# A change to a kernel

A Trainium2 kernel in Tile for eight cores. Each change is traced through the code before it is run; then its result is given, and at the end why.

## The inputs

From the reference program:

~~~python
kernel_name = 'mk_sandwich_d2_jaxref_r8_121982'
~~~

The reference program's inputs, by name, type and shape, before any split over the cores:

~~~text
L0_attn_X: bfloat16 [2, 1024, 128]
L0_attn_W_qkv: bfloat16 [128, 3072]
L0_attn_W_out: bfloat16 [1024, 128]
L0_ffn_norm_weight: bfloat16 [128]
L0_ffn_router_w: bfloat16 [8, 128]
L0_ffn_sw1: bfloat16 [128, 512]
L0_ffn_sb1: bfloat16 [512]
L0_ffn_sw2: bfloat16 [512, 128]
L0_ffn_sb2: bfloat16 [128]
L0_ffn_ew1: bfloat16 [8, 128, 512]
L0_ffn_eb1: bfloat16 [8, 512]
L0_ffn_ew2: bfloat16 [8, 512, 128]
L0_ffn_eb2: bfloat16 [8, 128]
L1_attn_Wq: bfloat16 [2048, 128]
L1_attn_Wk: bfloat16 [2048, 128]
L1_attn_Wv: bfloat16 [2048, 128]
L1_attn_Wo: bfloat16 [128, 2048]
L1_attn_lambda_q1: bfloat16 [8, 128]
L1_attn_lambda_k1: bfloat16 [8, 128]
L1_attn_lambda_q2: bfloat16 [8, 128]
L1_attn_lambda_k2: bfloat16 [8, 128]
L1_attn_rms_scale: bfloat16 [256]
L1_ffn_w1_w: bfloat16 [512, 128]
L1_ffn_w1_s: bfloat16 [512]
L1_ffn_w2_w: bfloat16 [512, 128]
L1_ffn_w2_s: bfloat16 [512]
L1_ffn_h1_w: bfloat16 [512, 512]
L1_ffn_h1_s: bfloat16 [512]
L1_ffn_h2_w: bfloat16 [512, 512]
L1_ffn_h2_s: bfloat16 [512]
L1_ffn_w3_w: bfloat16 [128, 512]
L1_ffn_w3_s: bfloat16 [128]
~~~

## The kernel

This version passes the check below. Parts that the changes do not touch are left out, as marked.

~~~python
import math
import concourse.bass as bass
from concourse import mybir
from concourse.masks import make_identity
AF = mybir.ActivationFunctionType
ALU = mybir.AluOpType
AX = mybir.AxisListType.X
ENG = mybir.EngineType
BF, F16, F32, I32, U32 = (
    mybir.dt.bfloat16,
    mybir.dt.float16,
    mybir.dt.float32,
    mybir.dt.int32,
    mybir.dt.uint32,
# ... lines 15 to 32 left out
    return spec
class Clock:
    def __init__(self):
# ... lines 36 to 51 stand in the diff
            return 500.0 if n <= 64 else 150 + 1.1 * n
        n = max([n] + [i.free_size() for i in ins if not i.dtype == BF])
        return 70 + (1.05 if wide else 0.55) * n + 60 * sum(1 for i in ins if i.free_size() == 1)
    def see(self, e, name, a, kw):
        aps = [v for v in a if isinstance(v, bass.AP)]
        out = kw.get("out")
        if out is None:
# ... lines 59 to 61 left out
        ins = aps + [v for k, v in kw.items() if isinstance(v, bass.AP) and k not in ("out", "accum_out")]
        outs = [out] + ([kw["accum_out"]] if kw.get("accum_out") is not None else [])
# ... lines 64 to 78 left out
        self.mark = max(self.mark, end + lat)
# ... lines 80 to 87 left out
            return r
        return call
class Stream:
# ... lines 91 to 96 stand in the diff
    V, S, G, T = Engine(ck, "D", nc.vector), Engine(ck, "A", nc.scalar), Engine(ck, "G", nc.gpsimd), Engine(ck, "P", nc.tensor)
    out = outs[0]
    with (
        tc.tile_pool(name="cst", bufs=1) as cst,
        tc.tile_pool(name="ps", bufs=1, space=bass.MemoryType.PSUM) as ps,
    ):
        cur = {}
        bank = {}
        def free_at(tag):
            n = bank.get(tag, [None])[0]
            return max(ck.w.get(n, 0.0), ck.r.get(n, 0.0))
        def ptile(tag, shape, dt=F32):
            n = 2 if tag == "S" else 1
            t = ps.tile(shape, dt, name="ps" + tag, tag=tag, bufs=n)
            q = bank.setdefault(tag, [])
            if len(q) == n:
                ck.r[t[:].name] = free_at(tag)
                q.pop(0)
            q.append(t[:].name)
            return t
        def wk(shape, dt, name, **kw):
            return cur["wk"].tile(shape, dt, name=name, **kw)
# ... lines 119 to 131 left out
        G.memset(rows[:], 0.0)
# ... lines 133 to 179 left out
        id32 = cst.tile([128, 128], F32, name="id32")
        make_identity(nc, id32[:])
        ones32 = cst.tile([128, 128], F32, name="ones32")
# ... lines 183 to 187 left out
        mhalf = cst.tile([128, 8], F32, name="mhalf")
        G.memset(mhalf[:], -0.5)
        onesb = cst.tile([128, 1], BF, name="onesb")
# ... lines 191 to 195 left out
        for r in range(2):
            G.memset(cbt[r][:, 8:9], 1.0)
        idb = cst.tile([128, 128], BF, name="idb")
        idh = cst.tile([128, 128], F16, name="idh")
        V.tensor_copy(idb[:], id32[:])
        V.tensor_copy(idh[:], id32[:])
        ident = {F32: id32, BF: idb, F16: idh}
# ... lines 203 to 214 left out
        held = {}
        side_tags = ["A", "B"]
        timed = [False]
        slots = [False]
        def now():
            return ck.t["P"]
        def acq(*tags):
            while True:
                free = [t for t in tags if not held.get(t) and (not timed[0] or free_at(t) <= now() + 150)]
                if free:
                    t = min(free, key=free_at)
                    held[t] = True
                    return t
                yield POLL
        def rel(t):
            held[t] = False
        def run(g):
            while True:
                try:
                    next(g)
                except StopIteration as e:
                    return e.value
        side = []
        def add(gen, prio, low=False):
            side.append(Stream(gen, prio, low))
            side.sort(key=lambda x: x.prio)
        def pump(lo=-1, hi=99):
            for x in list(side):
                if not lo <= x.prio <= hi or x.gate > now() + 50 or ck.t["D"] > now() + (500 if x.low else 2500):
                    continue
                ck.mark = 0.0
                print("STEP %d %s"%(now(), x.gen.gi_code.co_name))
                try:
                    y = next(x.gen)
                except StopIteration:
                    side.remove(x)
# ... lines 251 to 259 stand in the diff
                return True
            return False
        def wait_for(cond):
            n = 0
            while not cond():
                if not pump():
                    ck.t["P"] += 50
                    n += 1
                    assert n < 20000, [(x.gen.gi_code.co_name, x.gate, now()) for x in side]
        def fill(end, slack, urgent=900):
            first = True
            while first or now() + 300 < end + slack:
                if pump():
                    first = False
                elif now() + 50 < end:
                    ck.t["P"] += 50
                else:
                    break
            while now() + 300 < end + urgent and pump(0, 1.5):
                pass
        def evac(dst, src):
            if timed[0] and not slots[0] and ck.t["A"] < ck.t["D"] + 100:
                S.copy(dst, src)
            else:
                V.tensor_copy(dst, src)
        def exchange(dst, src, pattern, kind):
            with tc.collective(replica_groups=GROUPS, shared_outs=[dst[:]], sems=1) as cc:
                (recv,) = cc.sems
                inc = cc.remote_dma_broadcast_einops(dst[:], src, remote_sem=recv, **{kind: pattern})
                cc.wait_inc(recv, inc, acquire=[dst[:]])
            ck.t["G"] = max(ck.t["G"], ck.w.get(src.name, 0.0)) + 300
            ck.w[dst[:].name] = ck.t["G"] + 3300
        def network(safe):
            D0 = F32 if safe else F16
            D1 = F32 if safe else BF
            sfx = "s" if safe else "f"
            NW = 514 if safe else 520
            def guard():
                sq = wk([128, 384], BF, "sq", bufs=1)
                acc = wk([128, 2], F32, "sqacc")
                S.activation(sq[:], W[:], AF.Square, accum_out=acc[:, 0:1])
                S.activation(sq[:, 0:128], Wo0[:], AF.Square, accum_out=acc[:, 1:2])
                pg = ptile("E", [128, 2, 128])
                for i in range(2):
                    T.matmul(pg[:, i, :], lhsT=W[:, i:384:3], rhs=W[:, i:384:3], start=True, stop=True)
                yield
                gr = wk([128, 2, 128], BF, "gr", bufs=1)
                V.tensor_tensor(out=gr[:], in0=pg[:], in1=bd[:].unsqueeze(1).to_broadcast([128, 2, 128]), op=ALU.mult)
                pf = ptile("B", [128, 2])
                T.matmul(pf[:], lhsT=ones32[:], rhs=acc[:], start=True, stop=True)
                pm = ptile("O", [128, 2, 128])
                T.matmul(pm[:, 0, :], lhsT=gr[:, 0, :], rhs=gr[:, 1, :], start=True, stop=True)
                T.matmul(pm[:, 1, :], lhsT=gr[:, 1, :], rhs=gr[:, 0, :], start=True, stop=True)
# ... lines 313 to 324 left out
                pt = ptile("B", [128, 2])
# ... lines 326 to 351 left out
            xc = [st([128, 128], F32, "xc", tag="xc%d" % b) for b in range(2)]
            mu = [st([128, 2], F32, "mu", tag="mu%d" % b) for b in range(2)]
# ... lines 354 to 360 left out
            def norm0(b, half, fast):
                sl = slice(4 * half, 4 * half + 4)
                cs = range(4 * half, 4 * half + 4)
                s6 = wk([128, 4, 6], F32, "s6")
                rs = wk([128, 4], F32, "rs0", bufs=2)
                ve = wk([128, 4], F32, "ve0")
# ... lines 367 to 386 left out
            def flip0(b, half, h, tag, eng):
                pt = ptile(tag, [128, 4, 128], D0)
# ... lines 389 to 448 left out
            def safe_probs(score, scale):
# ... lines 450 to 455 left out
                V.tensor_scalar(out=nm[:], in0=m[:], scalar1=-scale, scalar2=0.0, op0=ALU.mult, op1=ALU.add)
# ... lines 457 to 459 left out
                for n in range(2):
                    pt = ptile("A", [128, 4, 128])
                    for c in range(4):
                        T.transpose(pt[:, c, :], e[:, 4 * n + c, :], id32[:])
                    V.tensor_copy(pT[:, 4 * n : 4 * n + 4, :], pt[:])
                return pT
            snd, rcv = [None, None], [None, None]
            def send_tile(b):
                snd[b] = st([128, 8, 128], D0, "snd", tag="snds" if safe else "snd%d" % b)
            def normalize(Os):
                On = wk([128, 4, 128], D0, "On", tag="On" + sfx)
# ... lines 471 to 473 left out
                for j in range(2):
                    V.tensor_tensor(out=On[:, :, 64 * j : 64 * j + 64], in0=Os[j][:, :, 0:64], in1=rl[:, j, :].unsqueeze(2).to_broadcast([128, 4, 64]), op=ALU.mult)
                return On
            def post0(b, qh, On):
                t = yield from acq(*side_tags)
                pt = ptile(t, [128, 4, 128], D0)
                for g in range(4):
                    T.transpose(pt[:, g, :], On[:, g, :], ident[D0][:])
                OT = wk([128, 4, 128], D0, "OT", tag="OT" + sfx)
                V.tensor_copy(OT[:], pt[:])
                rel(t)
                yield
                t = yield from acq(*side_tags)
                po = ptile(t, [128, 4, 128])
                for g in range(4):
                    T.matmul(po[:, g, :], lhsT=OT[:, g, :], rhs=Wod[:], start=True, stop=True)
                if qh == 0:
                    send_tile(b)
                V.tensor_copy(snd[b][:, 4 * qh : 4 * qh + 4, :], po[:])
                rel(t)
                if qh == 1:
                    rcv[b] = st([128, 8, 128], D0, "rcv", tag="rcvs" if safe else "rcv%d" % b)
                    exchange(rcv[b], snd[b][:], "R p S f -> S p R f", "rearrange")
            def l0_safe(b):
                for qh in range(2):
                    Os = [ptile("OE"[j], [128, 4, 65]) for j in range(2)]
                    for j in range(2):
                        hs = slice(64 * j, 64 * j + 64)
                        for g in range(4):
                            pT = safe_probs(lambda s, n: T.matmul(s[:, n, :], lhsT=QT[b][hs, 4 * qh + g, :], rhs=KT[b][hs, 4 * n : 4 * n + 4, :], start=True, stop=True), SC0)
                            for c in range(8):
# ... lines 505 to 548 stand in the diff
            for b in range(2):
                src1[b] = st([128, 258], D1, "src1", tag="src1%d" % b)
# ... lines 551 to 566 stand in the diff
                V.tensor_scalar(out=nT[:], in0=pn[:], scalar1=vec[:, 36:37], scalar2=0.0, op0=ALU.mult, op1=ALU.add)
                rel(t)
# ... lines 569 to 575 stand in the diff
                    T.matmul(pl[:], lhsT=nT[:], rhs=vec[:, 37:45], start=True, stop=True)
                    z = wk([128, 8], F32, "z", tag="z%d" % b, bufs=1)
                    V.tensor_scalar(out=z[:], in0=pl[:], scalar1=-1.0, scalar2=80.0, op0=ALU.mult, op1=ALU.min)
                    rel(t)
# ... lines 580 to 589 left out
                    V.max_index(out=ix[:], in_max=mx[:], in_values=pr[:])
                    sm = wk([128, 1], F32, "sm", tag="sm%d" % b, bufs=1)
                    V.tensor_scalar(out=sm[:], in0=mx[:, 0:1], scalar1=mx[:, 1:2], scalar2=1e-6, op0=ALU.add, op1=ALU.add)
# ... lines 593 to 612 stand in the diff
                    yield from router()
                te = yield from acq(*reversed(side_tags))
# ... lines 615 to 621 stand in the diff
                    for c in range(4):
                        T.matmul(ph[:, c, :], lhsT=ew1[:, e, c * 128 : (c + 1) * 128], rhs=nTb[:], start=True, stop=e not in PE_BIAS)
                        if e in PE_BIAS:
                            T.matmul(ph[:, c, :], lhsT=rows[0:36, :], rhs=idb[0:36, 4 * e + c : 4 * e + c + 1].to_broadcast([36, 128]), start=False, stop=True)
                    hb = wk([128, 4, 128], BF, "hb", tag="hb%d" % (0 if not timed[0] else b), bufs=4)
                    if e in PE_BIAS and timed[0] and (not slots[0] or ck.t["A"] < ck.t["D"] - 1500):
                        S.activation(hb[:], ph[:], AF.Relu)
                    elif e in PE_BIAS:
                        V.tensor_scalar(out=hb[:], in0=ph[:], scalar1=0.0, scalar2=0.0, op0=ALU.max, op1=ALU.add)
                    else:
                        V.tensor_tensor(out=hb[:], in0=ph[:], in1=nb1[:, 4 * e : 4 * e + 4].unsqueeze(2).to_broadcast([128, 4, 128]), op=ALU.max)
                    hbs[e] = hb
                    rel(t)
                def w2(e):
                    for c in range(4):
                        T.matmul(eo[:, e % 4, :], lhsT=hbs[e][:, c, :], rhs=ew2[:, e, c, :], start=(c == 0), stop=(c == 3 and e < 8))
                    if e == 8:
                        T.matmul(eo[:, 0, :], lhsT=cT[:], rhs=cbias[:], start=False, stop=True)
                def fold(e):
                    na = wk([128, 128], F32, "facc", tag="facc%d" % b, bufs=3)
                    if e == 0:
                        V.tensor_scalar(out=na[:], in0=eo[:, 0, :], scalar1=cb[:, 0:1], scalar2=0.0, op0=ALU.mult, op1=ALU.add)
                    else:
                        V.scalar_tensor_tensor(out=na[:], in0=eo[:, e % 4, :], scalar=cb[:, e : e + 1], in1=acc[0][:], op0=ALU.mult, op1=ALU.add)
                    acc[0] = na
                done = [0]
                def folds(n):
# ... lines 649 to 687 stand in the diff
                for mq in range(4):
                    t = yield from acq(*side_tags)
                    pq = ptile(t, [128, 4, 128])
                    for i in range(4):
                        m = 4 * mq + i
                        T.matmul(pq[:, i, :], lhsT=com["t"][:, m // 2, (m % 2) * 128 : (m % 2) * 128 + 128], rhs=src1[b][:, 130:258], start=True, stop=True)
                    qt = st([128, 4, 128], D1, "q1", tag="q1%d%s" % (mq, "s" if safe else "%d" % b))
                    evac(qt[:], pq[:])
                    Q1[b][mq] = qt
                    rel(t)
# ... lines 698 to 703 left out
            def l1_exp(i, s):
                b, o, c = i // 16, i // 8 % 2, i % 8
                pt = cur["pp"].tile([128, 8, 128], BF, name="P", tag="P", bufs=20)
# ... lines 707 to 713 stand in the diff
                    tu = yield from (acq("O", "E") if slots[0] or safe else acq("O", "E", "A", "B"))
                    U = ptile(tu, [128, 2, 129])
                    for i in range(2):
                        if safe:
                            qm = Q1[b][h // 2][:, (2 * h + i) % 4, :]
                            pT = safe_probs(lambda s, n: [T.matmul(s[:, n, 128 * k : 128 * k + 128], lhsT=qm, rhs=ag[b][:, 4 * n + k, 130:258], start=True, stop=True) for k in range(4)], SC1)
                        for c in range(8):
# ... lines 721 to 782 stand in the diff
                yield
                ta = yield from acq(*side_tags)
# ... lines 785 to 791 left out
                V.scalar_tensor_tensor(out=gg[:], in0=th[:], scalar=1.0, in1=pa[:], op0=ALU.add, op1=ALU.mult)
                rel(ta)
                t = yield from acq(*side_tags)
# ... lines 795 to 798 left out
                hb = wk([128, 4, 128], BF, "hb1", tag="hb1%d" % b, bufs=1)
                V.scalar_tensor_tensor(out=hb[:], in0=gg[:], scalar=0.5, in1=pc[:], op0=ALU.mult, op1=ALU.mult)
                rel(t)
                return hb
            def ffn1_b(b, hb):
                for wT in (h1T, h2T):
                    t = yield from acq(*side_tags)
                    pa = ptile(t, [128, 4, 128])
                    for oc in range(4):
                        for ic in range(4):
                            T.matmul(pa[:, oc, :], lhsT=wT[:, ic, oc * 128 : (oc + 1) * 128], rhs=hb[:, ic, :], start=(ic == 0), stop=(ic == 3))
                    hb = wk([128, 4, 128], BF, "hb2", tag="hb2%d" % b)
                    S.activation(hb[:], pa[:], AF.Gelu)
                    rel(t)
                    yield
                t = yield from acq(*side_tags)
# ... lines 815 to 825 stand in the diff
                cs = st([128, NW], D1, "cs")
                if safe:
# ... lines 828 to 836 left out
                t = yield from acq(*side_tags)
                pw = ptile(t, [128, 2, 128], D1)
                for e in range(2):
                    T.transpose(pw[:, e, :], wo[:, e * 128 : (e + 1) * 128], ident[D1][:])
                rsc = wk([128, 2], F32, "rsc")
                V.tensor_scalar(out=rsc[:], in0=vec[:, 62:64], scalar1=1.0 - LAMBDA_INIT, scalar2=0.0, op0=ALU.mult, op1=ALU.add)
                woT = wk([128, 2, 128], D1, "woT", tag="woT" + sfx, bufs=1)
                V.tensor_tensor(out=woT[:], in0=pw[:], in1=rsc[:].unsqueeze(2).to_broadcast([128, 2, 128]), op=ALU.mult)
                rel(t)
                yield
                t = yield from acq(*side_tags)
# ... lines 848 to 856 left out
                V.tensor_tensor(out=ll[:], in0=vec[:, 64:68:2], in1=vec[:, 65:68:2], op=ALU.mult)
                if safe:
                    V.tensor_copy(cs[:, 0:256], pa[:, 0:2, :].rearrange("p a b -> p (a b)"))
                    G.memset(cs[:, 513:514], 0.0)
# ... lines 861 to 863 left out
                rel(t)
                yield
                t = yield from acq(*side_tags)
                pl = ptile(t, [128, 2])
                T.matmul(pl[:], lhsT=ones32[:], rhs=ll[:], start=True, stop=True)
                le = wk([128, 2], F32, "le")
                V.tensor_scalar(out=le[:], in0=pl[:], scalar1=38.0, scalar2=0.0, op0=ALU.min, op1=ALU.add)
                rel(t)
# ... lines 872 to 875 left out
                tail = cs[:, 512:514] if safe else cs[:, 512:516].bitcast(F32)
                V.tensor_scalar(out=tail[:, 0:1], in0=ex[:, 0:1], scalar1=ex[:, 1:2], scalar2=LAMBDA_INIT, op0=ALU.subtract, op1=ALU.add)
                if not safe:
                    t = yield from acq(*side_tags)
                    pn = ptile(t, [128, 2, 128])
# ... lines 881 to 899 left out
                    pt = ptile(t, [128, 2])
# ... lines 901 to 914 left out
                tails = com["t"][:, :, 512:514] if safe else com["t"][:, :, 512:516].bitcast(F32)
                V.tensor_copy(lam[:], tails[:, :, 0])
                com["lam"] = lam
                if not safe:
                    oks = wk([128, 8], F32, "oks")
                    V.tensor_copy(oks[:], tails[:, :, 1])
# ... lines 921 to 923 left out
                    t = yield from acq(*side_tags)
                    pt = ptile(t, [128, 2])
                    T.matmul(pt[0:1, 0:1], lhsT=om[:], rhs=ones32[:, 0:1], start=True, stop=True)
                    V.tensor_scalar(out=fi[:], in0=pt[0:1, 0:1], scalar1=127.5, scalar2=0.0, op0=ALU.is_lt, op1=ALU.add)
                    rel(t)
            def prep_vec():
                t = yield from acq(*side_tags)
                pv = ptile(t, [128, 128], BF)
                T.transpose(pv[:], rows[:], idb[:])
                V.tensor_copy(vec[:], pv[:, 0:68])
                V.tensor_copy(vecb[:], pv[:, 0:36])
                V.tensor_scalar(out=nb1[:], in0=vec[:, 0:36], scalar1=-1.0, scalar2=0.0, op0=ALU.mult, op1=ALU.add)
                rel(t)
                yield
            def prep_ffn0():
                z = wk([128, 36, 9], BF, "zb", bufs=1)
                G.memset(z[:], 0.0)
                es = [e for e in range(9) if e not in PE_BIAS]
                for e in es:
                    G.tensor_copy(z[:, 4 * e : 4 * e + 4, e], vecb[:, 4 * e : 4 * e + 4])
                yield ew2
                t = yield from acq(*side_tags)
                pb = ptile(t, [128, 128])
                for e in es:
                    for c in range(4):
                        T.matmul(pb[0:9, :], lhsT=z[:, 4 * e + c, :], rhs=ew2[:, e, c, :], start=(e == es[0] and c == 0), stop=(e == es[-1] and c == 3))
                V.tensor_tensor(out=cbias[:], in0=pb[0:9, :], in1=b2[:], op=ALU.add)
                rel(t)
                cbdone["done"] = True
                return
                yield
            def prep_ffn1():
                dg = cur["st"].tile([128, 17, 128], BF, name="dg")
                for k in range(0, 17, 4):
                    yield
                    n = min(4, 17 - k)
                    V.tensor_tensor(out=dg[:, k : k + n, :], in0=idb[:].unsqueeze(1).to_broadcast([128, n, 128]), in1=vec[:, 45 + k : 45 + k + n].unsqueeze(2).to_broadcast([128, n, 128]), op=ALU.mult)
                yield w3n
                jobs = []
                for n, k0, dst in ((w1n, 0, w1T), (w2n, 4, w2T)):
                    jobs.append(([n[:, c, :] for c in range(4)], [k0 + c for c in range(4)], dst[:].rearrange("p (a b) -> p a b", a=4)))
                for n, k0, dst in ((h1n, 8, h1T), (h2n, 12, h2T)):
                    for oc in range(4):
                        jobs.append(([n[:, oc, 128 * c : 128 * c + 128] for c in range(4)], [k0 + oc] * 4, dst[:, :, oc * 128 : (oc + 1) * 128]))
                jobs.append(([w3n[:, 128 * c : 128 * c + 128] for c in range(4)], [16] * 4, w3T[:]))
                for blocks, ks, dst in jobs:
                    t = yield from acq(*side_tags)
                    pt = ptile(t, [128, 4, 128])
                    for c in range(4):
# ... lines 973 to 979 stand in the diff
                for b in range(2):
                    run(head_late(b)) if b else (head(b), proj(b, 0, 1, QT[b], gam[:], "A", "v"), own(b))
                    l0_safe(b)
                    if b == 0:
                        run(prep_l1())
                    run(ffn0(b))
# ... lines 986 to 992 stand in the diff
            timed[0] = True
            for t, at in ((x[0], 2.6), (W, 2.8), (Wo0, 2.9), (x[1], 3.5), (rows, 10), (wq1, 17), (wk1, 17.5), (wv1, 18), (wo1, 18.5), (ew2, 24), (b2, 25), (ew1, 27), (w1n, 28), (w2n, 28), (h1n, 28), (h2n, 28), (w3n, 28.5)):
                ck.w[t[:].name] = at * 1000.0
            def prep():
# ... lines 997 to 1003 stand in the diff
                rel(t)
                yield
# ... lines 1006 to 1016 left out
            def l0_values(i):
# ... lines 1018 to 1023 left out
                ck.t["P"] += 109
                if c == 7:
                    return normalize(Os[0])
            def post(i, On):
                b, qh = i // 16, i // 8 % 2
                yield On
                yield from post0(b, qh, On)
# ... lines 1031 to 1056 stand in the diff
                head(0)
                add(tail_q0(), 2)
# ... lines 1059 to 1064 stand in the diff
                        vnext = 0
                    pt = cur["pp"].tile([128, 2, 512], BF, name="P", tag="P", bufs=20)
                    S.activation(pt[:], ss.pop(i)[:], AF.Exp, scale=SC0)
                    print("EST0", i, ck.t["A"]-900)
                    P[0][i] = pt
                    end = ck.t["A"]
                    while vnext < i and (vnext % 8 or vnext == 0 or vnext < i - 1):
                        On = l0_values(vnext)
                        if On is not None:
                            add(post(vnext, On), 0)
                        vnext += 1
                    if i == 5:
                        own(0)
# ... lines 1078 to 1089 stand in the diff
                wait_for(lambda: ag[0] is not None and com.get("lam") is not None)
                qd = [False, False]
                def queries(b):
                    yield from l1_q(b)
                    yield ag[b]
                    qd[b] = True
# ... lines 1096 to 1101 stand in the diff
                add(both(1), 4)
                for i in range(32):
                    b, o, c = i // 16, i // 8 % 2, i % 8
# ... lines 1105 to 1107 left out
                    print("EST1", i, ck.t["A"]-900)
                    end = ck.t["A"]
                    if c == 7:
                        add(values(b, o), 0)
                    if not asked and ag[1] is not None:
                        asked = True
                        add(queries(1), 1)
                    if i == 14:
                        while not qd[1]:
                            if not asked and ag[1] is not None:
                                asked = True
                                add(queries(1), 1)
                            wait_for(lambda: qd[1] or (not asked and ag[1] is not None))
                    pump(0, 0)
                    pump(0.5, 3.5)
                    pump(0.5, 3.5)
                    fill(end, 200, 0)
                    if i + 2 < 32:
# ... lines 1126 to 1134 stand in the diff
            tc.tile_pool(name="fpp", bufs=1) as cur["pp"],
        ):
            network(False)
        held.clear()
        v = nc.values_load(fi[0:1, 0:1], min_val=0, max_val=1)
        with tc.If(v != 0):
            with (
                tc.tile_pool(name="sst", bufs=1) as cur["st"],
                tc.tile_pool(name="swk", bufs=1) as cur["wk"],
            ):
                network(True)
~~~

## The check

Each version is built for the chip and then run in the instruction-level simulator with its race detector on. The run must end, and the outputs must be finite and agree with the reference within bounds. A version can fail by a data race, a semaphore race, a deadlock, NaN or inf, wrong values, a read of memory that it has not written, or a refusal by the build. The simulator fills memory that was never written with NaN and refuses most reads of bytes that still belong to an earlier tile. Tile gives a tile its slot at its first write; tiles of one tag take their slots in the order in which the code first writes them, while other ready work may be reordered; a deadlock over slots is found when the kernel is built.

## Change 1, to the kernel above

~~~diff
--- before.py
+++ after.py
@@ -36,16 +36,17 @@
         self.t = {"P": 0.0, "A": 0.0, "D": 0.0, "G": 0.0}
         self.w, self.r, self.by = {}, {}, {}
         self.mark = 0.0
+        self.rate = 1.95
     def cost(self, e, name, out, ins, kw):
         n = out.free_size()
         wide = out.dtype == F32 or any(str(i.space).endswith("PSUM") for i in ins)
         if e == "P":
             l = kw.get("lhsT", ins[0])
             if l.dtype == F32:
-                return 2.1 * n + 60
+                return 4.1 * n / self.rate + 60
             if l.shape[0] == 64:
                 return 186.0
-            return n / 1.95 + (11 if n == 65 else 2)
+            return n / self.rate + (11 if n == 65 else 2)
         if e == "A":
             return 60 + 0.83 * n
         if e == "G":
@@ -91,6 +92,7 @@
     def __init__(self, gen, prio, low=False):
         self.gen, self.prio, self.low, self.gate = gen, prio, low, 0.0
 POLL = "poll"
+GO = "go"
 def kernel(tc, ins, outs):
     nc = tc.nc
     ck = Clock()
@@ -251,9 +253,9 @@
                     return True
                 if y is None:
                     x.gate = ck.mark
-                elif y is POLL:
+                elif y is POLL or y is GO:
                     x.gate = 0.0
-                    if ck.mark == 0.0:
+                    if ck.mark == 0.0 and y is POLL:
                         continue
                 else:
                     x.gate = ck.w.get(y[:].name, 0.0)
@@ -505,44 +507,50 @@
                                 T.matmul(Os[j][:, g, :], lhsT=pT[:, c, :], rhs=Va[b][:, c, j, :], start=(c == 0), stop=(c == 7))
                     run(post0(b, qh, normalize(Os)))
             var = [None, None]
-            def advance(b, o, eps, dt, name):
-                s6 = wk([128, 6], F32, "as6", tag="as6%d" % b)
+            def advance(b, o, eps, dt, name, into=None):
+                def small(n, w=1):
+                    return wk([128, w], F32, n, tag="%s%d" % (n, b), bufs=2)
+                s6 = small("as6", 6)
                 V.bn_stats(s6[:], o)
+                mv = small("amv", 2)
+                V.bn_aggr(mv[:], s6[:])
+                ve = small("ave")
+                V.tensor_scalar(out=ve[:], in0=mv[:, 1:2], scalar1=1e-5, scalar2=0.0, op0=ALU.add, op1=ALU.add)
+                r = small("ar")
+                G.tensor_tensor(out=r[:], in0=ve[:], in1=mhalf[:, 0:1], op=ALU.pow)
+                last = eps is None
+                if last:
+                    d = wk([128, 128], F32, "ad", tag="ad%d" % b)
+                    V.tensor_scalar(out=d[:], in0=o, scalar1=mv[:, 0:1], scalar2=0.0, op0=ALU.subtract, op1=ALU.add)
+                    xm = wk([128, 128], F32, "axm", tag="axm%d" % b)
+                    V.tensor_scalar(out=xm[:], in0=xc[b][:], scalar1=mu[b][:, 0:1], scalar2=0.0, op0=ALU.add, op1=ALU.add)
+                    x4 = wk([128, 128], BF, name, tag="%s%d" % (name, b))
+                    V.scalar_tensor_tensor(out=x4[:], in0=d[:], scalar=r[:], in1=xm[:], op0=ALU.mult, op1=ALU.add)
+                    return x4
                 junk = wk([128, 128], F32, "junk", bufs=1)
-                cov = wk([128, 1], F32, "cov", tag="cov%d" % b)
+                cov = small("cov")
                 V.scalar_tensor_tensor(out=junk[:], in0=o, scalar=2.0 / 128.0, in1=xc[b][:], op0=ALU.mult, op1=ALU.mult, accum_out=cov[:])
-                mv = wk([128, 2], F32, "amv", tag="amv%d" % b)
-                V.bn_aggr(mv[:], s6[:])
-                ve = wk([128, 1], F32, "ave", tag="ave%d" % b)
-                V.tensor_scalar(out=ve[:], in0=mv[:, 1:2], scalar1=1e-5, scalar2=0.0, op0=ALU.add, op1=ALU.add)
-                r = wk([128, 1], F32, "ar", tag="ar%d" % b)
-                G.tensor_tensor(out=r[:], in0=ve[:], in1=mhalf[:, 0:1], op=ALU.pow)
-                yield
                 pv = mu[b][:, 1:2] if var[b] is None else var[b][:]
-                vpe = wk([128, 1], F32, "vpe", tag="vpe%d" % b)
-                V.tensor_scalar(out=vpe[:], in0=pv, scalar1=eps or 0.0, scalar2=0.0, op0=ALU.add, op1=ALU.add)
-                q = wk([128, 1], F32, "aq", tag="aq%d" % b)
+                vpe = small("vpe")
+                V.tensor_scalar(out=vpe[:], in0=pv, scalar1=eps, scalar2=0.0, op0=ALU.add, op1=ALU.add)
+                q = small("aq")
                 V.tensor_scalar(out=q[:], in0=mv[:, 1:2], scalar1=r[:], scalar2=cov[:], op0=ALU.mult, op1=ALU.add)
-                s = wk([128, 1], F32, "as", tag="as%d" % b)
-                if eps is not None:
-                    v2 = wk([128, 1], F32, "av2", tag="av2%d" % b)
-                    V.tensor_scalar(out=v2[:], in0=q[:], scalar1=r[:], scalar2=vpe[:], op0=ALU.mult, op1=ALU.add)
-                    G.tensor_tensor(out=s[:], in0=v2[:], in1=mhalf[:, 0:1], op=ALU.pow)
+                s = small("as")
+                v2 = small("av2")
+                V.tensor_scalar(out=v2[:], in0=q[:], scalar1=r[:], scalar2=vpe[:], op0=ALU.mult, op1=ALU.add)
+                G.tensor_tensor(out=s[:], in0=v2[:], in1=mhalf[:, 0:1], op=ALU.pow)
                 t = wk([128, 128], F32, "at", tag="at%d" % b)
                 V.tensor_scalar(out=t[:], in0=o, scalar1=mv[:, 0:1], scalar2=r[:], op0=ALU.subtract, op1=ALU.mult)
-                if eps is None:
-                    x4 = wk([128, 128], BF, name)
-                    V.scalar_tensor_tensor(out=x4[:], in0=t[:], scalar=mu[b][:, 0:1], in1=xc[b][:], op0=ALU.add, op1=ALU.add)
-                    return x4
                 xn = wk([128, 128], F32, "xn%d" % b, tag="xn%d" % b, bufs=2)
                 V.tensor_tensor(out=xn[:], in0=t[:], in1=xc[b][:], op=ALU.add)
                 xc[b] = xn
-                vn = wk([128, 1], F32, "vn%d" % b, tag="vn%d" % b, bufs=2)
+                vn = small("vn")
                 V.tensor_scalar(out=vn[:], in0=q[:], scalar1=r[:], scalar2=pv, op0=ALU.mult, op1=ALU.add)
                 var[b] = vn
-                yield
-                h = wk([128, 128], dt, name, tag=name + sfx)
-                V.tensor_scalar(out=h[:], in0=xn[:], scalar1=s[:], scalar2=0.0, op0=ALU.mult, op1=ALU.add)
+                h = into
+                if h is None:
+                    h = wk([128, 128], dt, name, tag=name + sfx)[:]
+                V.tensor_scalar(out=h, in0=xn[:], scalar1=s[:], scalar2=0.0, op0=ALU.mult, op1=ALU.add)
                 return h
             ag = [None, None]
             src1 = [None, None]
@@ -551,16 +559,18 @@
                 G.memset(src1[b][:, 128:130], 1.0)
             def ffn0(b):
                 yield rcv[b]
+                while b and timed[0] and not free1[0]:
+                    yield POLL
                 t = yield from acq(*side_tags)
                 pf = ptile(t, [128, 128])
                 for k in range(8):
                     T.matmul(pf[:], lhsT=ident[D0][:], rhs=rcv[b][:, k, :], start=(k == 0), stop=(k == 7))
-                n = yield from advance(b, pf[:], 1e-13, F32, "n0")
+                n = advance(b, pf[:], 1e-13, F32, "n0")
                 rel(t)
                 yield
                 t = yield from acq(*side_tags)
                 pn = ptile(t, [128, 128])
-                T.transpose(pn[:], n[:], id32[:])
+                T.transpose(pn[:], n, id32[:])
                 nTb = wk([128, 128], BF, "nTb", tag="nTb%d" % b, bufs=1)
                 V.tensor_scalar(out=nTb[:], in0=pn[:], scalar1=vec[:, 36:37], scalar2=0.0, op0=ALU.mult, op1=ALU.add)
                 nT = wk([128, 128], F32, "nT", tag="nT%d" % b, bufs=1)
@@ -569,7 +579,7 @@
                 yield
                 cb = cbt[b]
                 cT = wk([9, 128], F32, "cT", tag="cT%d" % b, bufs=1)
-                routed = [False]
+                routed, turned = [False], [False]
                 def router():
                     t = yield from acq(*side_tags)
                     pl = ptile(t, [128, 8])
@@ -593,20 +603,20 @@
                     ixf = wk([128, 2], F32, "ixf", tag="ixf%d" % b, bufs=1)
                     V.tensor_copy(ixf[:], ix[:, 0:2])
                     V.reciprocal(sm[:], sm[:])
-                    yield
                     ws = wk([128, 2], F32, "ws", tag="ws%d" % b, bufs=1)
                     V.tensor_scalar(out=ws[:], in0=mx[:, 0:2], scalar1=sm[:], scalar2=0.0, op0=ALU.mult, op1=ALU.add)
                     c2 = wk([128, 8], F32, "c2", tag="c2%d" % b, bufs=1)
                     V.tensor_scalar(out=c2[:], in0=iota[:], scalar1=ixf[:, 1:2], scalar2=ws[:, 1:2], op0=ALU.is_equal, op1=ALU.mult)
                     V.tensor_scalar(out=cb[:, 0:8], in0=iota[:], scalar1=ixf[:, 0:1], scalar2=ws[:, 0:1], op0=ALU.is_equal, op1=ALU.mult)
                     V.tensor_tensor(out=cb[:, 0:8], in0=cb[:, 0:8], in1=c2[:], op=ALU.add)
+                    routed[0] = True
                     yield
                     t = yield from acq(*side_tags)
                     pc = ptile(t, [128, 128])
                     T.transpose(pc[0:9, :], cb[:], id32[:])
                     V.tensor_copy(cT[:], pc[0:9, :])
                     rel(t)
-                    routed[0] = True
+                    turned[0] = True
                 if timed[0]:
                     add(router(), 0.9 + b)
                 else:
@@ -615,7 +625,7 @@
                 eo = ptile(te, [128, 4, 128])
                 hbs, acc = {}, [None]
                 def ready_cb():
-                    return routed[0] and (not timed[0] or "done" in cbdone)
+                    return turned[0] and (not timed[0] or "done" in cbdone)
                 def w1(e):
                     t = yield from acq(*side_tags)
                     ph = ptile(t, [128, 4, 128])
@@ -649,39 +659,42 @@
                     while routed[0] and done[0] < n:
                         fold(done[0])
                         done[0] += 1
+                def out(e):
+                    while done[0] <= e - 4:
+                        folds(e - 3)
+                        if done[0] <= e - 4:
+                            yield POLL
+                    yield hbs[e]
+                    if e == 8:
+                        while not ready_cb():
+                            yield POLL
+                    w2(e)
+                    folds(e)
                 for e in range(9):
-                    if e >= 4:
-                        while done[0] <= e - 5:
-                            folds(e - 4)
-                            if done[0] <= e - 5:
-                                yield POLL
                     yield from w1(e)
-                    if e >= 1:
-                        if e >= 2:
-                            yield hbs[e - 1]
-                        w2(e - 1)
-                    folds(e - 1)
-                yield hbs[8]
-                while done[0] < 5 or not ready_cb():
-                    folds(8)
-                    yield POLL
-                w2(8)
-                folds(8)
+                    if e >= 2:
+                        yield from out(e - 2)
+                    else:
+                        yield GO
+                for e in (7, 8):
+                    yield from out(e)
                 yield
                 folds(9)
                 rel(te)
-                h = yield from advance(b, acc[0][:], 1e-5, D1, "h2")
-                G.tensor_copy(src1[b][:, 0:128], h[:])
+                h = advance(b, acc[0][:], 1e-5, D1, "h2", src1[b][:, 0:128])
                 yield
                 t = yield from acq(*side_tags)
                 pt = ptile(t, [128, 128], D1)
-                T.transpose(pt[:], h[:], ident[D1][:])
+                T.transpose(pt[:], h, ident[D1][:])
                 V.tensor_copy(src1[b][:, 130:258], pt[:])
                 rel(t)
                 ag[b] = st([128, 8, 258], D1, "ag", tag="ags" if safe else "ag%d" % b)
                 exchange(ag[b], src1[b][:], "R p f -> S p R f", "repeat")
+                free1[0] = True
             Q1 = [[None] * 4, [None] * 4]
             cbdone = {}
+            free1 = [False]
+            prepped = [False]
             P = [{}, {}]
             com = {}
             def l1_q(b):
@@ -707,7 +720,7 @@
                 S.activation(pt[:].rearrange("p a b -> p (a b)"), s[:].rearrange("p a b -> p (a b)"), AF.Exp, scale=SC1)
                 P[b][o, c] = pt
             oacc = [None, None]
-            def l1_values(b, o):
+            def l1_values(b, o, done=None):
                 Un = wk([128, 4, 128], D1, "Un", tag="Un" + sfx)
                 for hh in range(4):
                     h = 4 * o + hh
@@ -721,62 +734,55 @@
                             l = pT[:, c, :] if safe else P[b][o, c][:, 2 * hh + i, :]
                             T.matmul(U[:, i, :], lhsT=l, rhs=ag[b][:, c, 0:129], start=(c == 0), stop=(c == 7))
                         if i == 0:
-                            yield
+                            yield GO
                     rl = wk([128, 2], F32, "rl1")
                     V.reciprocal(rl[:], U[:, :, 128])
                     u2 = wk([128, 128], F32, "u2")
                     V.tensor_scalar(out=u2[:], in0=U[:, 1, 0:128], scalar1=rl[:, 1:2], scalar2=com["lam"][:, h : h + 1], op0=ALU.mult, op1=ALU.mult)
                     V.scalar_tensor_tensor(out=Un[:, hh, :], in0=U[:, 0, 0:128], scalar=rl[:, 0:1], in1=u2[:], op0=ALU.mult, op1=ALU.subtract)
                     rel(tu)
-                    yield
+                    if hh % 2 and done is not None:
+                        done(Un, hh // 2)
+                    if hh < 3:
+                        yield GO
                 return Un
-            def l1_project(b, o, Un):
+            def l1_project(b, o, Un, p):
                 cm = com["t"]
                 t = yield from acq(*side_tags)
-                pt = ptile(t, [128, 4, 128], D1)
-                for hh in range(4):
-                    T.transpose(pt[:, hh, :], Un[:, hh, :], ident[D1][:])
-                UT = wk([128, 4, 128], D1, "UT", tag="UT" + sfx)
+                pt = ptile(t, [128, 2, 128], D1)
+                for k in range(2):
+                    T.transpose(pt[:, k, :], Un[:, 2 * p + k, :], ident[D1][:])
+                UT = wk([128, 2, 128], D1, "UT", tag="UT" + sfx)
                 V.tensor_copy(UT[:], pt[:])
                 rel(t)
                 yield
                 t = yield from acq(*side_tags)
-                pg = ptile(t, [128, 4, 128])
-                for hh in range(4):
-                    T.matmul(pg[:, hh, :], lhsT=cm[:, 4 * o + hh, 256:384], rhs=UT[:, hh, :], start=True, stop=True)
-                TU = wk([128, 4, 128], D1, "TU", tag="TU" + sfx)
-                V.tensor_tensor(out=TU[:], in0=pg[:], in1=UT[:], op=ALU.mult)
-                rel(t)
-                yield
-                t = yield from acq(*side_tags)
-                pm = ptile(t, [128, 4])
-                one = ones32[:, 0:1] if safe else onesb[:]
-                for hh in range(4):
-                    T.matmul(pm[:, hh : hh + 1], lhsT=TU[:, hh, :], rhs=one, start=True, stop=True)
-                ms = wk([128, 4], F32, "ms")
-                V.tensor_scalar(out=ms[:], in0=pm[:], scalar1=1.0 / 256.0, scalar2=1e-5, op0=ALU.mult, op1=ALU.add)
-                rel(t)
-                rr = wk([128, 4], F32, "rr")
-                G.tensor_tensor(out=rr[:], in0=ms[:], in1=mhalf[:, 0:4], op=ALU.pow)
-                t = yield from acq(*side_tags)
-                pb = ptile(t, [128, 4, 128])
-                for hh in range(4):
-                    T.matmul(pb[:, hh, :], lhsT=UT[:, hh, :], rhs=cm[:, 4 * o + hh, 384:512], start=True, stop=True)
-                yield
-                for hh in range(4):
+                pg = ptile(t, [128, 2, 256])
+                for k in range(2):
+                    T.matmul(pg[:, k, :], lhsT=UT[:, k, :], rhs=cm[:, 4 * o + 2 * p + k, 256:512], start=True, stop=True)
+                ms = wk([128, 2], F32, "ms")
+                tu = wk([128, 128], F32, "junk2", bufs=1)
+                for k in range(2):
+                    V.scalar_tensor_tensor(out=tu[:], in0=pg[:, k, 0:128], scalar=1.0 / 256.0, in1=Un[:, 2 * p + k, :], op0=ALU.mult, op1=ALU.mult, accum_out=ms[:, k : k + 1])
+                me = wk([128, 2], F32, "me")
+                V.tensor_scalar(out=me[:], in0=ms[:], scalar1=1e-5, scalar2=0.0, op0=ALU.add, op1=ALU.add)
+                rr = wk([128, 2], F32, "rr")
+                G.tensor_tensor(out=rr[:], in0=me[:], in1=mhalf[:, 0:2], op=ALU.pow)
+                yield
+                for k in range(2):
                     na = wk([128, 128], F32, "oacc%d" % b, tag="oacc%d" % b, bufs=2)
                     if oacc[b] is None:
-                        V.tensor_scalar(out=na[:], in0=pb[:, hh, :], scalar1=rr[:, hh : hh + 1], scalar2=0.0, op0=ALU.mult, op1=ALU.add)
+                        V.tensor_scalar(out=na[:], in0=pg[:, k, 128:256], scalar1=rr[:, k : k + 1], scalar2=0.0, op0=ALU.mult, op1=ALU.add)
                     else:
-                        V.scalar_tensor_tensor(out=na[:], in0=pb[:, hh, :], scalar=rr[:, hh : hh + 1], in1=oacc[b][:], op0=ALU.mult, op1=ALU.add)
+                        V.scalar_tensor_tensor(out=na[:], in0=pg[:, k, 128:256], scalar=rr[:, k : k + 1], in1=oacc[b][:], op0=ALU.mult, op1=ALU.add)
                     oacc[b] = na
                 rel(t)
             def ffn1_a(b):
-                h3 = yield from advance(b, oacc[b][:], 1e-5, BF, "h3")
+                h3 = advance(b, oacc[b][:], 1e-5, BF, "h3")
                 yield
                 t = yield from acq(*side_tags)
                 pt = ptile(t, [128, 128], BF)
-                T.transpose(pt[:], h3[:], idb[:])
+                T.transpose(pt[:], h3, idb[:])
                 h3T = wk([128, 128], BF, "h3T")
                 V.tensor_copy(h3T[:], pt[:])
                 rel(t)
@@ -815,11 +821,11 @@
                 po = ptile(t, [128, 128])
                 for ic in range(4):
                     T.matmul(po[:], lhsT=hb[:, ic, :], rhs=w3T[:, ic, :], start=(ic == 0), stop=(ic == 3))
-                x4 = yield from advance(b, po[:], None, BF, "x4")
+                x4 = advance(b, po[:], None, BF, "x4")
                 rel(t)
                 return x4
             def finish(b, x4):
-                fin = wk([128, 8, 128], BF, "fin", bufs=1)
+                fin = wk([128, 8, 128], BF, "fin", tag="fin%d" % (0 if safe else b), bufs=1)
                 exchange(fin, x4[:], "R p f -> S p R f", "repeat")
                 nc.sync.dma_start(out=out[b].rearrange("(r p) f -> p r f", p=128), in_=fin[:])
             def prep_l1():
@@ -973,7 +979,9 @@
                         T.matmul(pt[:, c, :], lhsT=blocks[c], rhs=dg[:, ks[c], :], start=True, stop=True)
                     evac(dst, pt[:])
                     rel(t)
-                    yield
+                    if dst is not jobs[-1][2]:
+                        yield GO
+                prepped[0] = True
             if safe:
                 timed[0] = False
                 side_tags[:] = ["A", "B", "E", "O"]
@@ -986,7 +994,8 @@
                     run(l1_q(b))
                     for o in range(2):
                         Un = run(l1_values(b, o))
-                        run(l1_project(b, o, Un))
+                        for p in range(2):
+                            run(l1_project(b, o, Un, p))
                     x4 = run(ffn1_b(b, run(ffn1_a(b))))
                     finish(b, x4)
                 return
@@ -997,7 +1006,7 @@
                 yield rows
                 yield from prep_vec()
                 add(prep_ffn1(), 9, True)
-                add(prep_l1(), 3.5)
+                add(prep_l1(), 1.4)
             def tail_q0():
                 t = yield from acq(*side_tags)
                 proj(0, 0, 1, QT[0], gam[:], t, "v")
@@ -1031,26 +1040,27 @@
                 if qh == 1:
                     add(ffn0(b), 1 + b)
             oct_done = [0]
-            left = [2, 2]
+            left = [4, 4]
             blocks = [0]
             tails = [0]
-            def project(b, o, Un):
+            def project(b, o, Un, p):
                 yield Un
-                yield from l1_project(b, o, Un)
+                yield from l1_project(b, o, Un, p)
                 left[b] -= 1
             def values(b, o):
-                Un = yield from l1_values(b, o)
+                yield from l1_values(b, o, lambda Un, p: add(project(b, o, Un, p), 1))
                 oct_done[0] += 1
-                add(project(b, o, Un), 1)
             def both(b):
                 while left[b]:
                     yield POLL
+                while b and not exps_done[0]:
+                    yield POLL
+                while not prepped[0]:
+                    yield POLL
                 hb = yield from ffn1_a(b)
-                tails[0] += 1
-                while tails[0] < 2 or not exps_done[0]:
+                while not exps_done[0]:
                     yield POLL
-                print("ESTT", b, now())
-                fins[b] = yield from ffn1_b(b, hb)
+                finish(b, (yield from ffn1_b(b, hb)))
             fins = [None, None]
             exps_done = [False]
             with tc.manual_schedule(engines={ENG.PE, ENG.Activation, ENG.DVE}):
@@ -1059,6 +1069,7 @@
                 add(prep(), 3)
                 own0 = [False]
                 slots[0] = True
+                ck.rate = 1.95
                 ss = {0: l0_scores(0), 1: l0_scores(1)}
                 for i in range(32):
                     if i == 0:
@@ -1078,12 +1089,14 @@
                     if i == 14:
                         wait_for(lambda: ready1[0])
                     if i == 16:
-                        add(prep_ffn0(), 4)
+                        add(prep_ffn0(), 8)
                     fill(end, 500)
                     if i + 2 < 32:
                         ss[i + 2] = l0_scores(i + 2)
+                    pump(0, 1.5)
                 On = l0_values(31)
                 slots[0] = False
+                ck.rate = 1.3
                 add(post(31, On), 0)
                 side_tags[:] = ["A", "O", "E", "B"]
                 P[0].clear()
@@ -1096,6 +1109,7 @@
                 add(queries(0), 0)
                 wait_for(lambda: qd[0])
                 slots[0] = True
+                ck.rate = 1.95
                 ss = {0: l1_scores(0), 1: l1_scores(1)}
                 asked = False
                 add(both(0), 4)
@@ -1126,9 +1140,8 @@
                         ss[i + 2] = l1_scores(i + 2)
                 exps_done[0] = True
                 slots[0] = False
+                ck.rate = 1.3
                 wait_for(lambda: not side)
-                for b in range(2):
-                    finish(b, fins[b])
         with (
             tc.tile_pool(name="fst", bufs=1) as cur["st"],
             tc.tile_pool(name="fwk", bufs=2) as cur["wk"],
~~~

### Trace

1. The diff in order.
   - Clock gains `rate`; costs only.
   - `GO` is a new yield value in `pump`.
   - `advance` becomes a plain function. Its small tiles go through `small` (bufs=2). New tags are `ad%d`, `axm%d` and `x4%d`, and `into` writes `src1` directly.
   - `ffn0` gets a `free1` gate, a `routed`/`turned` split, and a w1/w2/fold pipeline that lags by two (`out`).
   - `l1_values` gets a callback per pair of heads.
   - `l1_project` works on two heads, with `pg` [128,2,256], `junk2` and `me`; `TU` and the ones matmul go.
   - `fin` is tagged per batch. `prepped` is added. `both` finishes its own batch. Priorities change.

2. `GO` in `pump`: `elif y is POLL or y is GO: x.gate = 0.0`, and only POLL may `continue`. GO therefore falls to `return True` and never reaches `y[:]`. In `run` every yielded value is ignored. Closed.

3. `advance` no longer yields, so every caller must drop `yield from`.
   - `ffn0` (both calls), `ffn1_a` and `ffn1_b` all do.
   - Results are APs for `n`, `h` and `h3`, and the transposes use `n`, `h`, `h3` without `[:]`. The last form returns a tile, and `finish` uses `x4[:]`.
   - All three generators still contain yields. Types agree.

4. Arithmetic of the last form: old (o-m)·r + mu + xc; new d = o-m, xm = xc+mu, x4 = d·r + xm. Equal. `po` is read by `bn_stats` and `d`, both before `rel(t)`. Each instruction has at most one PSUM input.

5. Slot reuse under the fixed DVE order.
   - `vn` has two slots and three values: vn3 takes vn1's slot while `pv` is vn2, and vn1's last read was in the second call.
   - `xn` follows the same pattern: xn3 is computed from xn2, and x4 reads xn3.
   - `junk`, with one slot, is written and finished inside a call.
   - r and s are written by GpSimd, and DVE reads them later; Tile supplies those waits. No slot has a reader emitted after its successor's write.

6. `into`: is all of `src1[b]` written before the exchange? Columns 128:130 come from `G.memset(src1[b][:, 128:130], 1.0)`, 0:128 from the final `tensor_scalar`, and 130:258 from the `tensor_copy` of `pt`. The transpose's input has dtype D1 and uses `ident[D1]`. All 258 columns are covered.

7. The expert pipeline by hand. `eo` is one 2 KiB bank holding four 512 B groups.
   - Trips e=0 and 1: w1 only. Trip 2: w1(2), then w2(0), folds(0), which does nothing.
   - Trip 6: w1(6), then out(4). It needs done > 0: folds(1) folds expert 0 if routed, else POLL. Then w2(4) overwrites column group 0.
   - End: out(7) needs fold 3 and out(8) needs fold 4; after out(8), folds(9).
   - After w2(e), `folds(e)` reaches at most e-1, so no fold precedes its matmuls.
   - `start` clears written-bits over the whole bank. Could that break an open group? Each w2 issues its four matmuls without a yield, and w2(8)'s fifth, `cT`·`cbias`, follows directly. No two groups are open, and cleared bits leave the data, as the Trainium skill's PSUM page states.
   - `hb` has 4 slots. At w1(e) the slot's old owner is e-4, whose w2 came on trip e-2. Free.

8. `routed[0]` now rises before `cT` exists. Folds read `cb`, whose last DVE write precedes that line. `cT` is read only in w2(8), behind `turned[0]` in `ready_cb`. In the safe network the router runs inline, so both flags are set. The local `out` shadows the kernel's `out` only inside `ffn0`; `finish` sees the outer one.

9. Can `free1` starve anything? Batch 1 polls before acquiring any tag. Batch 0 sets the flag after its exchange, and `wait_for` on `ag[0]` pumps it. Its holds are `te` plus one transient tag; with tags A and B the other serves router, `prep_ffn0` and w1 in turn, none keeping it while polling for a second. `prep_ffn0` at priority 8 is reached by an unrestricted `pump()`. The i==14 wait likewise pumps `ffn0(1)`. No cycle of held tags appears.

10. `l1_project` values: `pg[q,m]` = sum over d of UT[d,q]·cm[d,m]. Multiplied by Un[q,m] and summed over m, it is the same quadratic form that the old TU and ones matmul gave. Scaling 1/256, then +1e-5, agrees.
    - Columns 256:512 join the old 256:384 and 384:512. Both NW (514, 520) contain them.
    - `pg` is 2·256·4 = 2048 B, exactly one bank; each matmul is 256 columns and self-contained.
    - `scalar_tensor_tensor` with `accum_out` is the form `cov` uses, with one PSUM input and one SBUF input. `rr` is a GpSimd pow on SBUF. Legal.

11. The callback at hh=1 gives p=0 with `Un` rows 0 and 1 already written; at hh=3, p=1. `left = [4, 4]` matches 2 octets × 2 pairs. Later writes of rows 2 and 3 touch other bytes.
    - Might two-slot tiles overrun? `UT` and `rr` live across a yield, so three projects open together could misorder them. Pairs appear about every four head steps at priority 1, and each needs three steps; two can overlap. A third overlap is not ruled out by a line, but would need the first to stall through a whole octet's half.
    - `Un` has two slots: `values(1,0)` starts after i=23, long after octet (0,0)'s projects were queued at i of roughly 10 to 15.

12. `P` with 20 slots: exp 20 needs `values(0,0)` emitted. It is added at i=7 and has eight pieces. `pump(0, 0)` gives one per trip and `fill` more, so it ends near i=14. `GO` removes gates, which brings reads forward.

13. Tail: `both` waits for `left`, `prepped` (set after the last `evac`), and `exps_done`, which is set before `wait_for(lambda: not side)`. `prep_ffn1` ends without a yield after the job whose `dst` is `jobs[-1][2]`, then sets the flag. `finish(0)` may precede batch 1's FFN. Every core issues the same order, and `fin0`/`fin1` are separate 2 KiB buffers, so remote writes for b=1 do not meet the read of b=0.

14. Space: fast growth is about 4096 (`ad`, `axm`) + 2048 (`fin`) + 512 (`junk2`) + 512 (`x4`), less 2048 (`TU`), 1024 (`UT`) and 512 (`h2`), near 3.6 KB. The pool total lies in lines left out, so it cannot be formed.

15. Weighing: no certain fault was found. The riskiest new access is w2(e) over `eo[:, e % 4]`, closed by `while done[0] <= e - 4`. Residual risks are the unseen SBUF total and a slot order among overlapping projects. The forecast is that the version passes.

Verdict before the run: it passes the check (chance of passing: 77 in 100).

### Result

The version passed the check.

## Why change 1 passed

A near version deadlocked:

~~~text
concourse.bass_interp.DeadlockException: Deadlock detected!
Tile vn_3439 (needed by I-3440, InstTensorScalarPtr from kernel.py::87) is waiting for a slot of tag 'vn0' of pool 'swk' (bufs=1); all of that tag's slots are held by vn_3243.
Tile ar_4190 (needed by I-4191, InstTensorTensor from kernel.py::87) is waiting for a slot of tag 'ar0' of pool 'swk' (bufs=1); all of that tag's slots are held by ar_3422.
If the tiles on a line above must be live at the same time, raise bufs= for their tag or give some of them another tag.
[cut]
~~~

From that version to this one:

~~~diff
--- before.py
+++ after.py
@@ -510,5 +510,5 @@
             def advance(b, o, eps, dt, name, into=None):
                 def small(n, w=1):
-                    return wk([128, w], F32, n, tag="%s%d" % (n, b))
+                    return wk([128, w], F32, n, tag="%s%d" % (n, b), bufs=2)
                 s6 = small("as6", 6)
                 V.bn_stats(s6[:], o)
@@ -695,4 +695,5 @@
             cbdone = {}
             free1 = [False]
+            prepped = [False]
             P = [{}, {}]
             com = {}
@@ -979,5 +980,7 @@
                     evac(dst, pt[:])
                     rel(t)
-                    yield GO
+                    if dst is not jobs[-1][2]:
+                        yield GO
+                prepped[0] = True
             if safe:
                 timed[0] = False
@@ -1004,5 +1007,5 @@
                 yield from prep_vec()
                 add(prep_ffn1(), 9, True)
-                add(prep_l1(), 3.5)
+                add(prep_l1(), 1.4)
             def tail_q0():
                 t = yield from acq(*side_tags)
@@ -1052,4 +1055,6 @@
                     yield POLL
                 while b and not exps_done[0]:
+                    yield POLL
+                while not prepped[0]:
                     yield POLL
                 hb = yield from ffn1_a(b)
~~~

The place where the near version broke is the running variance in `advance`. From the second call on, `pv = ... var[b][:]` is the previous `vn`. `V.tensor_scalar(out=vn[:], in0=q[:], scalar1=r[:], scalar2=pv, ...)` reads that tile while first writing the next one under the same tag, so two slots must be live inside one instruction.

The line that provides them is `return wk([128, w], F32, n, tag="%s%d" % (n, b), bufs=2)`. The near version had the same helper without `bufs=2`, so the pool's default applied. `fwk` gives 2, but the safe network's `swk` gives 1. The message names `vn0` of pool `swk` (bufs=1): `vn_3439`, needed by I-3440, waits for a slot held by `vn_3243`. The old tile cannot be released before the instruction that needs its slot, a self-wait.

The second line, `ar_4190` behind `ar_3422`, is likely a consequence, because the stalled instruction also reads `r`. The kernel before the change had an explicit `bufs=2` on `vn`; folding it into `small` dropped that in the near version. The rule is Tile's slot assignment at first write, shown by the message. A deadlock found at build gives no program to run.

On a chip. No chip run of this version is shown, and a pass in the simulator leaves that open.

The trace in hindsight. Step 5 decided it: "`vn` has two slots and three values", with `pv` the previous value. It did not note that `swk` defaults to one slot, nor that old and new `vn` meet in one instruction. Step 15 named `eo[:, e % 4]` as the riskiest access instead.

Step 11 is false in "each needs three steps": `project` first does `yield Un`, and `l1_project` yields twice, so four resumptions. Its claim about overlapping projects and the "i of roughly 10 to 15" were estimates, as was "near i=14" in step 12. Step 9's claim about the router rests partly on left-out lines.

The pass settles, for this build, the SBUF total left open in step 14 and the doubt over `UT` and `rr` slots.

To carry over. When tiles are moved into a helper that drops an explicit `bufs=`, check each tag whose old tile is read by the instruction that first writes its successor, in every pool the code runs with, here `swk` with bufs=1.
